# Nine-layer graph attention network with dense encoder and decoder

A Trainium2 kernel in raw Bass, and a series of changes to it. Each change is traced through the code, then its result is given.

`build_counts` turns the edge list into a resident matrix `counts` of pair counts: VectorE makes one-hot columns for blocks of 20 destinations, TensorE multiplies them into PSUM, and ScalarE stores 2c - 1. If the edges do not fit the windows, `whole` is 0 and a second path streams the counts from DRAM. `network` runs an encoder over five chunks of 625 nodes, nine attention layers and a decoder. Each layer walks 125 slots, five chunks of 25 tiles: ScalarE and VectorE form attention weights in a ring, TensorE accumulates them against `hidden`, and the next layer's features and maxima are woven into fixed slots. Every engine follows its own program, and counting semaphores order them.

## The inputs

The reference program's inputs, by name, type and shape:

~~~text
x: float32 [3125, 128]
src: int32 [53125]
dst: int32 [53125]
L0_gnn_enc_W: float32 [3, 128, 128]
L0_gnn_enc_b: float32 [3, 128]
L0_gnn_conv_W: float32 [9, 128, 128]
L0_gnn_conv_att_src: float32 [9, 128]
L0_gnn_conv_att_dst: float32 [9, 128]
L0_gnn_conv_b: float32 [9, 128]
L0_gnn_dec_W: float32 [3, 128, 128]
L0_gnn_dec_b: float32 [3, 128]
~~~

## The kernel

This version passes the check below. Parts that the changes do not touch are left out, as marked.

~~~python
import concourse.bass as bass
from concourse import mybir
from collections import namedtuple
from contextlib import ExitStack
F32 = mybir.dt.float32
I32 = mybir.dt.int32
U32 = mybir.dt.uint32
I16 = mybir.dt.int16
BF16 = mybir.dt.bfloat16
ALU = mybir.AluOpType
ACT = mybir.ActivationFunctionType
AX = mybir.AxisListType.X
NODES, FEAT, EDGES, LAYERS = 3125, 128, 53125, 9
SLOPE, LN_EPS, SOFTMAX_EPS = 0.2, 1e-5, 1e-16
LANES = 125
TILES = NODES // LANES
CHUNKS = 5
PER = TILES // CHUNKS
WIDE = PER * LANES
GRAIN = 25
ROWS = EDGES // GRAIN
ROWS_PER_LANE = ROWS // LANES
EDGES_PER_LANE = EDGES // LANES
BLOCK = 20
BLOCKS = -(-NODES // BLOCK)
TURN = 4
LAST_BASE = NODES - BLOCK
LAST_NEW = NODES - BLOCK * (BLOCKS - 1)
HALF = 80
WINDOW = 512
FETCHED = WINDOW - BLOCK
PASSES = WINDOW // 128
CODES = BLOCK * TILES
SHIFT = 12
NOWHERE = (1 << SHIFT) - 1
RING = 4
LEAD = 3
SLOTS = TILES * CHUNKS
TINY = 2.0 ** -64
HUGE = 2.0 ** 64
def gat_program(nc, x, src, dst, enc_W, enc_b, conv_W, att_src, att_dst, conv_b, dec_W, dec_b, out):
    packed_d = nc.dram_tensor("packed_d", [EDGES + FETCHED], I32, kind="Internal").ap()
    firsts_d = nc.dram_tensor("firsts_d", [ROWS], F32, kind="Internal").ap()
    windows_d = nc.dram_tensor("windows_d", [ROWS, FETCHED], I32, kind="Internal").ap()
    counts_d = nc.dram_tensor("counts_d", [LANES, TILES, BLOCKS * BLOCK], F32, kind="Internal").ap()
    overlapping = bass.AP(tensor=packed_d.tensor, offset=0, ap=[[GRAIN, ROWS], [1, FETCHED]])
    top = ExitStack()
    with top:
        def sb(name, shape, dt=F32, stack=top):
            return stack.enter_context(nc.sbuf_tensor(name, shape, dt))
        def sem(name):
            return top.enter_context(nc.semaphore(name))
        ident = sb("ident", [128, 128])
        att_cols = sb("att_cols", [128, LAYERS, 2])
        whole = sb("whole", [1, 1], I32)
        whole_ready = sem("whole_ready")
        psum = top.enter_context(nc.psum_tensor("psum", [128, 8, 512], F32))
        resident = ExitStack()
        with resident:
            counts = sb("counts", [LANES, TILES, NODES], I16, resident)
            build_counts(nc, src, dst, conv_W, att_src, att_dst, packed_d, firsts_d, windows_d,
                         overlapping, counts, ident, att_cols, whole, whole_ready, psum, sem)
            network(nc, x, enc_W, enc_b, conv_W, conv_b, dec_W, dec_b, out, counts, None, ident, att_cols,
                    whole, whole_ready, psum, sem)
        build_counts_of_any(nc, src, dst, counts_d, whole, whole_ready, psum, lambda name: sem("any_" + name))
        network(nc, x, enc_W, enc_b, conv_W, conv_b, dec_W, dec_b, out, None, counts_d, ident, att_cols,
                whole, whole_ready, psum, lambda name: sem("any_" + name))
def taken(engine, whole, whole_ready, when):
    engine.wait_ge(whole_ready, 1)
    return engine.If(engine.value_load(whole[0:1, 0:1], min_val=0, max_val=1) == when)
def build_counts(nc, src, dst, conv_W, att_src, att_dst, packed_d, firsts_d, windows_d,
                 overlapping, counts, ident, att_cols, whole, whole_ready, psum, sem):
    scope = ExitStack()
    with scope:
        def sb(name, shape, dt=F32, stack=scope):
            return stack.enter_context(nc.sbuf_tensor(name, shape, dt))
        edges = sb("edges", [LANES, 2, EDGES_PER_LANE], I32)
        packed = sb("packed", [LANES, EDGES_PER_LANE], I32)
        firsts = sb("firsts", [LANES, ROWS_PER_LANE])
        all_firsts = sb("all_firsts", [HALF, ROWS])
        below = sb("below", [HALF, ROWS], BF16)
        base_i = sb("base_i", [HALF, 2], I32)
        base = sb("base", [HALF, 2])
        rows_below = sb("rows_below", [HALF, 2])
        own_code = sb("own_code", [HALF, 2])
        held = sb("held", [HALF, 2])
        ones = sb("window_ones", [HALF, 1])
        first_row = sb("first_row", [HALF, 2], U32)
# ... lines 89 to 127 left out
        def _(sp):
# ... lines 129 to 138 left out
            sp.dma_start(packed_d[0:EDGES].rearrange("(p j) -> p j", p=LANES), packed[:, :]).then_inc(packed_out, 16)
            sp.dma_start(packed_d[EDGES:EDGES + FETCHED].rearrange("(a j) -> a j", a=1), beyond).then_inc(packed_out, 16)
            sp.wait_ge(firsts_in, 16)
            sp.dma_start(all_firsts[:, :], firsts_d.rearrange("(a j) -> a j", a=1).broadcast_to([HALF, ROWS])).then_inc(firsts_in, 16)
            sp.wait_ge(packed_out, 32)
            sp.dma_start(windows_d[:, :], overlapping).then_inc(windows_out, 16)
        @block.gpsimd
        def _(pool):
            nc.gpsimd.iota(base_i[:, :], [[BLOCK * HALF, 2]], base=0, channel_multiplier=BLOCK).then_inc(pool_setup, 1)
            nc.gpsimd.memset(beyond, NOWHERE << SHIFT).then_inc(pool_setup, 1)
            nc.gpsimd.iota(iota_i[:, :], [[1, CODES]], base=0, channel_multiplier=0,
                           allow_small_or_imprecise_dtypes=True).then_inc(pool_setup, 1)
            nc.gpsimd.iota(lane_numbers[:, :, :], [[1, LANES], [0, PASSES]], base=0, channel_multiplier=0,
                           allow_small_or_imprecise_dtypes=True).then_inc(pool_setup, 1)
            nc.gpsimd.memset(ident[:, :], 0.0).then_inc(pool_setup, 1)
            pool.wait_ge(pool_setup, 5)
# ... lines 155 to 162 left out
            for k in range(2):
                nc.gpsimd.indirect_dma_start(
                    out=window[:, k, 0:FETCHED], out_offset=None, in_=windows_d[:, :],
                    in_offset=bass.IndirectOffsetOnAxis(ap=first_row[:, k:k + 1], axis=0)).then_inc(window_in[k], 16)
            for k in range(2):
                pool.wait_ge(window_in[k], 16)
        @block.vector
        def _(dve):
            done = [0]
            def link(ins):
                done[0] += 1
                ins.then_inc(step, 1)
                dve.wait_ge(step, done[0])
            dve.wait_ge(edges_in, 32)
            nc.vector.tensor_copy(firsts[:, :], edges[:, 1, :].rearrange("p (r g) -> p r g", g=GRAIN)[:, :, 0]).then_inc(firsts_ready, 1)
            nc.vector.scalar_tensor_tensor(out=packed[:, :], in0=edges[:, 1, :], scalar=float(1 << SHIFT), in1=edges[:, 0, :],
                                           op0=ALU.mult, op1=ALU.add).then_inc(packed_ready, 1)
            dve.wait_ge(pool_setup, 1)
            link(nc.vector.tensor_copy(base[:, :], base_i[:, :]))
# ... lines 182 to 185 left out
            for k in range(2):
                link(nc.vector.tensor_scalar(below[:, :], all_firsts[:, :], base[:, k:k + 1], None, ALU.is_lt, ALU.add,
                                             accum_out=rows_below[:, k:k + 1]))
            nc.vector.tensor_scalar(first_row[:, :], rows_below[:, :], -1.0, 0.0, ALU.add, ALU.max).then_inc(first_row_ready, 1)
            dve.wait_ge(step, done[0])
            nc.vector.memset(product[:, :], 0.0).then_inc(att_step, 1)
            dve.wait_ge(att_step, 1)
            dve.wait_ge(weights_in, 48)
            for l in range(LAYERS):
                for k in range(2):
                    nc.vector.tensor_tensor_reduce(out=product[:, :], in0=weights[:, l, :], in1=att[:, k, l, :], scale=1.0, scalar=0.0,
                                                   op0=ALU.mult, op1=ALU.add,
                                                   accum_out=att_cols[:, l, k:k + 1]).then_inc(att_step, 1)
                    dve.wait_ge(att_step, 2 * l + k + 2)
# ... lines 200 to 202 left out
            flat = window[:, :, :].rearrange("p k w -> p (k w)")
            link(nc.vector.tensor_scalar(tile_i[:, :], flat, NOWHERE, None, ALU.bitwise_and))
            link(nc.vector.tensor_copy(src_f[:, :], tile_i[:, :]))
            link(nc.vector.tensor_scalar(tile_i[:, :], src_f[:, :], 0.5, 1.0 / LANES, ALU.add, ALU.mult))
            link(nc.vector.tensor_copy(tile_f[:, :], tile_i[:, :]))
            link(nc.vector.scalar_tensor_tensor(out=lane_f[:, :], in0=tile_f[:, :], scalar=-float(LANES), in1=src_f[:, :], op0=ALU.mult, op1=ALU.add))
            link(nc.vector.tensor_scalar(wrong[:, :], lane_f[:, :], 0.0, None, ALU.is_lt))
            link(nc.vector.tensor_tensor(tile_f[:, :], tile_f[:, :], wrong[:, :], ALU.subtract))
            nc.vector.scalar_tensor_tensor(out=lane_f[:, :], in0=wrong[:, :], scalar=float(LANES), in1=lane_f[:, :], op0=ALU.mult, op1=ALU.add).then_inc(split_ready, 1)
            dve.wait_ge(split_ready, 1)
            link(nc.vector.tensor_scalar(tile_i[:, :], flat, SHIFT, None, ALU.logical_shift_right))
            for k in range(2):
                half = slice(WINDOW * k, WINDOW * (k + 1))
                link(nc.vector.tensor_scalar(code_f[:, half], tile_i[:, half], base[:, k:k + 1], float(TILES), ALU.subtract, ALU.mult))
            nc.vector.tensor_tensor(code_f[:, :], code_f[:, :], tile_f[:, :], ALU.add).then_inc(split_ready, 1)
            dve.wait_ge(split_ready, 2)
            link(nc.vector.memset(ones[:, :], 1.0))
            for k in range(2):
                half = slice(WINDOW * k, WINDOW * (k + 1))
                link(nc.vector.tensor_scalar(tile_f[:, half], code_f[:, half], own_code[:, k:k + 1], None, ALU.is_ge))
                link(nc.vector.scalar_tensor_tensor(out=tile_f[:, half], in0=code_f[:, half], scalar=float(CODES), in1=tile_f[:, half],
                                                    op0=ALU.is_lt, op1=ALU.mult))
            nc.vector.tensor_reduce(out=held[:, :], in_=tile_f[:, :].rearrange("p (k w) -> p k w", k=2), axis=AX,
                                    op=ALU.add).then_inc(held_ready, 1)
            dve.wait_ge(held_summed, 1)
            link(nc.vector.tensor_reduce(out=held[0:1, 0:1], in_=psum[0:1, 6, 0:2], axis=AX, op=ALU.add))
            nc.vector.tensor_scalar(whole[:, :], held[0:1, 0:1], float(EDGES + NODES), None, ALU.is_equal).then_inc(whole_ready, 1)
            dve.wait_ge(turned_copied, 2)
            def one_hots(b, odd):
                if not isinstance(b, int) or b > 1:
                    dve.wait_ge(hot_used, PASSES * b - PASSES)
                at = slice(b, b + 1) if isinstance(b, int) else bass.ds(b, 1)
                nc.vector.tensor_tensor(lane_hot[:, odd, :, :], lane_numbers[:, :, :], lane_t[:, at, :].broadcast_to([128, LANES, PASSES]),
                                        ALU.is_equal).then_inc(hot_ready, 1)
                for j in range(PASSES):
                    nc.vector.tensor_scalar(code_hot[:, odd, j, :], iota_i[:, :], code_t[:, j, at], None, ALU.is_equal).then_inc(hot_ready, 1)
            for b in range(TURN):
                one_hots(b, b % 2)
            with dve.Fori(1, BLOCKS // TURN) as turn:
                for b in range(TURN):
                    one_hots(TURN * turn + b, b % 2)
            for b in range(BLOCKS // TURN * TURN, BLOCKS):
                one_hots(b, b % 2)
        @block.tensor
        def _(pe):
            pe.wait_ge(pool_setup, 6)
            for n, part in enumerate((lane_f, code_f)):
                pe.wait_ge(split_ready, n + 1)
                for j in range(PASSES):
                    for k in range(2):
                        at = WINDOW * k + 128 * j
                        last = nc.tensor.transpose(psum[:, 2 * n + j // 2, 256 * (j % 2) + HALF * k:256 * (j % 2) + HALF * (k + 1)],
                                                   part[:, at:at + 128], ident[0:HALF, 0:HALF])
                last.then_inc(turned, 1)
            pe.wait_ge(held_ready, 1)
            nc.tensor.matmul(psum[0:1, 6, 0:2], ones[:, :], held[:, :], start=True, stop=True).then_inc(held_summed, 1)
            def count(b, odd):
                for j in range(PASSES):
                    pe.wait_ge(hot_ready, (PASSES + 1) * b + j + 2)
                    last = nc.tensor.matmul(psum[0:LANES, 4 + odd, 0:CODES], lane_hot[:, odd, :, j], code_hot[:, odd, j, :],
                                            start=j == 0, stop=j == PASSES - 1)
                    last.then_inc(hot_used, 1)
# ... lines 265 to 273 left out
        def _(act):
            for n, part in enumerate((lane_t, code_t)):
                act.wait_ge(turned, n + 1)
                columns_first = part[:, :, :].rearrange("p c j -> p j c") if part is lane_t else part[:, :, :]
                nc.scalar.activation(columns_first.rearrange("p (a b) c -> p a b c", a=2),
                                     psum[:, 2 * n:2 * n + 2, :].rearrange("p a (b c) -> p a b c", b=2)[:, :, :, 0:2 * HALF],
                                     ACT.Copy).then_inc(turned_copied, 1)
            def store(bank, at, first_dst, dsts, number):
                act.wait_ge(hot_used, number * PASSES)
                nc.scalar.activation(counts[:, :, at].rearrange("p t i -> p i t"),
                                     psum[0:LANES, bank, first_dst * TILES:(first_dst + dsts) * TILES].rearrange("p (i t) -> p i t", t=TILES),
                                     ACT.Copy, scale=2.0, bias=-1.0).then_inc(block_stored, 1)
# ... lines 286 to 289 left out
def build_counts_of_any(nc, src, dst, counts_d, whole, whole_ready, psum, sem):
    scope = ExitStack()
    with scope:
        def sb(name, shape, dt=F32):
            return scope.enter_context(nc.sbuf_tensor("any_" + name, shape, dt))
        COLUMNS = EDGES_PER_LANE + TILES
# ... lines 296 to 316 left out
        def _(sp):
            with taken(sp, whole, whole_ready, 0):
                sp.dma_start(dst_i[:, 0:EDGES_PER_LANE], dst.rearrange("(p j) -> p j", p=LANES)).then_inc(edges_in, 16)
                sp.dma_start(src_i[:, 0:EDGES_PER_LANE], src.rearrange("(p j) -> p j", p=LANES)).then_inc(edges_in, 16)
                with sp.Fori(0, BLOCKS) as b:
                    sp.wait_ge(block_copied, b + 1)
                    sp.dma_start(counts_d[:, :, bass.ds(BLOCK * b, BLOCK)], block_counts[:, :, :]).then_inc(block_stored, 16)
                sp.wait_ge(block_stored, 16 * BLOCKS)
        @block.gpsimd
        def _(pool):
            with taken(pool, whole, whole_ready, 0):
                for ends in (src_i, dst_i):
                    nc.gpsimd.iota(ends[:, EDGES_PER_LANE:COLUMNS], [[LANES, TILES]], base=0, channel_multiplier=1).then_inc(loops_set, 1)
                nc.gpsimd.iota(iota_i[:, :], [[1, CODES]], base=0, channel_multiplier=0,
                               allow_small_or_imprecise_dtypes=True).then_inc(loops_set, 1)
        @block.vector
        def _(dve):
            with taken(dve, whole, whole_ready, 0):
                done = [0]
                def link(ins):
                    done[0] += 1
                    ins.then_inc(step, 1)
                    dve.wait_ge(step, done[0])
                dve.wait_ge(edges_in, 32)
                dve.wait_ge(loops_set, 3)
# ... lines 342 to 350 left out
                def one_hots(j):
                    at = slice(j, j + 1) if isinstance(j, int) else bass.ds(j, 1)
                    nc.vector.tensor_scalar(lane_hot[:, :], iota_i[:, 0:LANES], lane_f[:, at], None, ALU.is_equal).then_inc(hot_ready, 1)
                    nc.vector.tensor_scalar(code_hot[:, :], iota_i[:, :], code_f[:, at], None, ALU.is_equal).then_inc(hot_ready, 1)
                def one_block(b):
                    if not isinstance(b, int):
                        dve.wait_ge(hot_used, COLUMNS * b)
                        nc.vector.tensor_scalar(code_f[:, :], code_f[:, :], float(CODES), None, ALU.subtract).then_inc(step, 1)
                        dve.wait_ge(step, b + done[0])
                    one_hots(0)
                    with dve.Fori(1, COLUMNS) as j:
                        dve.wait_ge(hot_used, COLUMNS * b + j)
                        one_hots(j)
                one_block(0)
# ... lines 365 to 367 left out
        def _(pe):
            def add_column(b, j):
                pe.wait_ge(hot_ready, 2 * (COLUMNS * b + j) + 2)
                fixed = isinstance(j, int)
                nc.tensor.matmul(psum[0:LANES, 4, 0:CODES], lane_hot[:, :], code_hot[:, :], start=fixed and j == 0,
                                 stop=fixed and j > 0, skip_group_check=True).then_inc(hot_used, 1)
            def one_block(b):
                if not isinstance(b, int):
                    pe.wait_ge(block_copied, b)
                add_column(b, 0)
                with pe.Fori(1, COLUMNS - 1) as j:
                    add_column(b, j)
                add_column(b, COLUMNS - 1)
# ... lines 381 to 385 left out
        def _(act):
            def one_block(b):
                act.wait_ge(hot_used, COLUMNS * b + COLUMNS)
                if not isinstance(b, int):
                    act.wait_ge(block_stored, 16 * b)
                nc.scalar.activation(block_counts[:, :, :].rearrange("p t i -> p i t"),
                                     psum[0:LANES, 4, 0:CODES].rearrange("p (i t) -> p i t", t=TILES),
                                     ACT.Copy, scale=2.0, bias=-1.0).then_inc(block_copied, 1)
            with taken(act, whole, whole_ready, 0):
                one_block(0)
                with act.Fori(1, BLOCKS) as b:
                    one_block(b)
def network(nc, x, enc_W, enc_b, conv_W, conv_b, dec_W, dec_b, out, counts, counts_d, ident, att_cols,
            whole, whole_ready, psum, sem):
    scope = ExitStack()
    with scope:
        streamed = counts is None
        when = 0 if streamed else 1
        def sb(name, shape, dt=F32):
            return scope.enter_context(nc.sbuf_tensor("any_" + name if streamed else name, shape, dt))
# ... lines 406 to 474 left out
        denom_step = sem("denom_step")
        denom_ready = sem("denom_ready")
        sigmoid_ready = sem("sigmoid_ready")
        result_ready = sem("result_ready")
        block = scope.enter_context(nc.Block())
        SUMS, FINISH, START = 0, 4, 5
        PER_BANK = 512 // LANES
        def piece(bank, i, n=LANES):
            return psum[0:n, bank + i // PER_BANK, LANES * (i % PER_BANK):LANES * (i % PER_BANK) + LANES]
        def sums(even_odd, i, a=0, b=FEAT + 1):
            at = (FEAT + 1) * (i % 3)
            return psum[0:LANES, SUMS + 2 * even_odd + i // 3, at + a:at + b]
        def fresh(second, i, a, b):
            n = 3 - i
            return psum[0:LANES, FINISH + 2 * second + i, 0:n * (FEAT + 2)].rearrange("p (t f) -> p t f", f=FEAT + 2)[:, :, a:b]
        HELD_BACK = PER
        EARLY = TILES - HELD_BACK
        def maxima(ahead, c, first=0, end=TILES):
            return [(ahead, c, t) for t in range(first, end)]
        def in_slots(last_layer):
            own = maxima(0, 1, EARLY) + maxima(0, 2) + maxima(0, 3) + maxima(0, 4)
            done = TILES * (CHUNKS - 1) - 9
            slots = [[] for _ in range(SLOTS)]
            for k, m in enumerate(own):
                slots[k * done // len(own)].append(m)
            if not last_layer:
                for k, m in enumerate(maxima(1, 0, 0, EARLY)):
                    slots[done + 2 + k * (SLOTS - 3 - done) // EARLY].append(m)
            return slots
        AT_END = [maxima(1, 1, 0, 2), maxima(1, 1, 2, 11), maxima(1, 0, EARLY), maxima(1, 1, 11, 14), maxima(1, 1, 14, EARLY)]
        BEFORE_LAYERS = [(0, to, t) for t in range(TILES) for to in (0, 1) if to == 0 or t < EARLY]
        DENOMINATORS, ADD_X = 0, 15
        NEXT_PE, NEXT_ACT = (4, 7, 8, 9, 10, 11), (1, 1, 2, 2, 3, 5, 6, 12, 13, 14)
        DECODER_PE, DECODER_ACT = (4, 7, 10, 13), (1, 1, 2, 2, 3, 5, 5, 8, 8, 11, 11, 14, 14)
        TURN_MAX, COLUMNS, SPREAD, ROWS = 17, 18, (19, 20, 21), TILES - 1 - LEAD
        ENCODER = sorted(((c, stage) for c in range(CHUNKS) for stage in range(5)), key=lambda cs: (2 * cs[0] + cs[1], cs[0]))
        def dense_number(c, stage):
            return [cs for cs in ENCODER if 1 <= cs[1] <= 3].index((c, stage))
        def maxed_at(l, m):
            ahead, c, t = m
            k = following(l) if ahead else l
            return maxed[parity(k, c)], TILES * alike_before(k, c) + t + 1
        node_rows = lambda c: slice(c * WIDE, (c + 1) * WIDE)
        @block.sync
        def _(sp):
            with taken(sp, whole, whole_ready, when):
                for c in range(CHUNKS):
                    sp.dma_start(x_all[:, PER * c:PER * (c + 1), :],
                                 x[node_rows(c), :].rearrange("(t p) f -> p t f", p=LANES)).then_inc(x_in[c], 16)
                sp.dma_start(enc_w, enc_W.rearrange("k i n -> i k n")).then_inc(consts_in, 16)
                sp.dma_start(enc_bias[:, :], enc_b.rearrange("k f -> f k"), allow_slow_non_contiguous=True).then_inc(consts_in, 16)
                sp.dma_start(dec_bias[:, :], dec_b.rearrange("k f -> f k"), allow_slow_non_contiguous=True).then_inc(consts_in, 16)
                sp.dma_start(conv_bias[:, :], conv_b.rearrange("k f -> f k"), allow_slow_non_contiguous=True).then_inc(consts_in, 16)
                def load_tile(tile, loaded, used, count, c, t):
                    sp.wait_ge(used, count)
                    sp.dma_start(tile[:, :], counts_d[:, t, chunk_columns(c)]).then_inc(loaded, 16)
                def load_maxima(l, these, before):
                    for m in these:
                        used, count = maxed_at(l, before) if before else (ones_set, 1)
                        load_tile(max_tile, max_tile_in, used, count, m[1], m[2])
                        before = m
                    return before
                def stream_layer(l):
                    last_layer = isinstance(l.number, int)
                    before = (0, 1, EARLY - 1)
                    for slot, these in enumerate(in_slots(last_layer)):
                        before = load_maxima(l, these, before)
                        load_tile(weigh_tile, weigh_tile_in, tile_used, TILES + SLOTS * l.number + slot, *divmod(slot, TILES))
                        if last_layer and slot % TILES == TILES - 1:
                            c = slot // TILES
                            if c:
                                store_result(c - 1)
                            load_x(c)
                    if not last_layer:
                        load_maxima(l, sum(AT_END, []), before)
                def load_weights(k):
                    at = slice(k, k + 1) if isinstance(k, int) else bass.ds(k, 1)
                    sp.dma_start(weights[:, 0:FEAT], conv_W[at, :, :].rearrange("l k n -> (l k) n")).then_inc(weights_in, 16)
                    sp.dma_start(weights[:, FEAT:FEAT + 2], att_cols[:, at, :].rearrange("p l a -> p (l a)")).then_inc(weights_in, 16)
                def load_x(c):
                    sp.dma_start(x_chunk.rearrange("p (t f) -> p t f", f=FEAT),
                                 x[node_rows(c), :].rearrange("(t p) f -> p t f", p=LANES)).then_inc(x_again, 16)
                def store_result(c):
                    sp.wait_ge(result_ready, c + 1)
                    sp.dma_start(out[node_rows(c), :].rearrange("(t p) f -> p t f", p=LANES),
                                 result.rearrange("p (t f) -> p t f", f=FEAT)).then_inc(stored, 16)
                load_weights(0)
# ... lines 562 to 584 left out
        def _(pool):
            with taken(pool, whole, whole_ready, when):
                nc.gpsimd.memset(hidden[:, 0, :, FEAT:FEAT + 1], 1.0).then_inc(ones_set, 1)
                nc.gpsimd.memset(hidden[:, 1, :, FEAT:FEAT + 1], 1.0).then_inc(ones_set, 1)
                pool.wait_ge(tile_used, SLOTS * (LAYERS - 1) + TILES)
                nc.gpsimd.memset(one_row, 1.0).then_inc(ones_set, 1)
        @block.vector
        def _(dve):
            with taken(dve, whole, whole_ready, when):
                ln = [0]
                def link(ins):
                    ln[0] += 1
                    ins.then_inc(ln_step, 1)
                    dve.wait_ge(ln_step, ln[0])
# ... lines 599 to 605 left out
                link(last)
                nc.vector.tensor_scalar(spread[:, 0, :], moments[:, :, 1], LN_EPS, None, ALU.add).then_inc(variance_ready, 1)
                dve.wait_ge(root_ready, 1)
                link(nc.vector.reciprocal(spread[:, 2, :], spread[:, 1, :]))
# ... lines 610 to 613 left out
                def normalise(c):
                    if c > 1:
                        dve.wait_ge(nodes_turned, c - 1)
                    for i in range(PER):
                        t = PER * c + i
                        last = nc.vector.tensor_scalar(nodes[c % 2][:, i, :], x_all[:, t, :], moments[:, t, 0:1],
                                                       spread[:, 1, t:t + 1], ALU.subtract, ALU.mult)
                    last.then_inc(nodes_ready, 1)
                maxima_taken = [0]
                def take_max(l, m, layers_before=None):
# ... lines 624 to 639 left out
                    else:
                        dve.wait_ge(done, count - 1)
                        ins = nc.vector.scalar_tensor_tensor(out=own, in0=code, scalar=al_s, in1=own, op0=ALU.min, op1=ALU.max)
                    ins.then_inc(done, 1)
                def columns(l, c):
                    g = step_number(l, c)
                    first = isinstance(g, int) and g == 0
                    dve.wait_ge(largest_turned, g + 1)
                    nc.vector.tensor_reduce(out=peak[:, 0:4], in_=psum[0:LANES, START, 0:4 * LANES].rearrange("p (i s) -> p i s", s=LANES),
                                            axis=AX, op=ALU.max).then_inc(col_step, 1)
                    nc.vector.tensor_reduce(out=peak[:, 4:5], in_=psum[0:LANES, START + 1, 0:LANES],
                                            axis=AX, op=ALU.max).then_inc(col_step, 1)
                    al_d = al[:, l.second, tile_range(c), 1]
                    if not first:
                        dve.wait_ge(rows_spread, 3 * g)
                    dve.wait_ge(col_step, 5 * g + 2)
                    nc.vector.tensor_scalar(row_cols[:, 0, :], peak[:, :], HUGE, None, ALU.mult).then_inc(col_step, 1)
                    dve.wait_ge(col_step, 5 * g + 3)
                    nc.vector.tensor_tensor(z_col[:, :], row_cols[:, 0, :], al_d, ALU.add).then_inc(col_step, 1)
                    dve.wait_ge(col_step, 5 * g + 4)
                    nc.vector.tensor_scalar(z_col[:, :], z_col[:, :], 0.0, (1 - SLOPE) / SLOPE, ALU.max, ALU.mult).then_inc(col_step, 1)
                    dve.wait_ge(col_step, 5 * g + 5)
                    nc.vector.tensor_tensor(z_col[:, :], z_col[:, :], row_cols[:, 0, :], ALU.add).then_inc(col_done, 1)
                    dve.wait_ge(col_done, g + 1)
                    nc.vector.tensor_scalar(row_cols[:, 1, :], z_col[:, :], SLOPE, None, ALU.mult).then_inc(cols_ready, 1)
                def exponent(l, c, t):
                    g = step_number(l, c)
                    if t == 0:
                        dve.wait_ge(rows_ready, g + 1)
                    dve.wait_ge(distance_ready, TILES * g + t + 1)
                    slot = ring[0:LANES, (TILES * c + t) % RING, :]
                    nc.vector.scalar_tensor_tensor(out=slot, in0=bent_row[:, parity(l, c), :], scalar=al_fifth[:, l.second, t:t + 1],
                                                   in1=slot, op0=ALU.subtract, op1=ALU.min).then_inc(exponent_ready, 1)
                def weigh(l, c, t):
                    g = step_number(l, c)
                    dve.wait_ge(exp_ready, TILES * g + t + 1)
                    slot = ring[0:LANES, (TILES * c + t) % RING, :]
                    if streamed:
                        dve.wait_ge(weigh_tile_in, 16 * (TILES * g + t) + 16)
                    code = weigh_tile[:, :] if streamed else counts[:, t, chunk_columns(c)]
                    nc.vector.scalar_tensor_tensor(out=slot, in0=code, scalar=1.0, in1=slot,
                                                   op0=ALU.add, op1=ALU.mult).then_inc(weight_ready, 1)
                def denominators(l, c):
                    g = step_number(l, c)
# ... lines 684 to 693 left out
                def add_x(c):
                    dve.wait_ge(sigmoid_ready, c + 1)
                    dve.wait_ge(x_again, 16 * c + 16)
                    nc.vector.tensor_tensor(result, result, x_chunk, ALU.add).then_inc(result_ready, 1)
                def layer(l):
                    last_layer = isinstance(l.number, int)
# ... lines 700 to 740 left out
        def _(pe):
            with taken(pe, whole, whole_ready, when):
                def turn_nodes(f, rows_read=None, second=0):
                    pe.wait_ge(nodes_ready, f + 1)
                    if rows_read is not None:
                        pe.wait_ge(rows_ready, rows_read)
                    for i in range(PER):
                        last = nc.tensor.transpose(piece(FINISH + 2 * second, i, 128), nodes[second][:, i, :], ident[0:LANES, 0:LANES])
                    last.then_inc(nodes_turned, 1)
                def dense(w, copied, second=0):
                    copied()
                    bank, x_t = FINISH + 2 * second, feats[second]
                    nc.tensor.matmul(psum[:, bank, 0:4 * LANES], w, x_t[:, 0:4 * LANES], start=True, stop=True)
                    nc.tensor.matmul(psum[:, bank + 1, 0:LANES], w, x_t[:, 4 * LANES:WIDE], start=True, stop=True).then_inc(dense_ready, 1)
                def make_hidden(f, k, first, frees_ring=False, second=0):
                    if first:
                        pe.wait_ge(weights_in, 32 * k + 32)
                    for i in range(PER):
                        at = (FEAT + 2) * (i % 3)
                        last = nc.tensor.matmul(psum[0:LANES, FINISH + 2 * second + i // 3, at:at + FEAT + 2],
                                                feats[second][:, LANES * i:LANES * (i + 1)],
                                                weights[:, :], start=True, stop=True)
                        if i == 0 and frees_ring:
                            last.then_inc(tile_used, TILES // CHUNKS)
                        if i < PER - 1:
                            yield
                    last.then_inc(hidden_mm, 1)
                    yield
                def run(parts):
                    for _ in parts:
                        pass
                pe.wait_ge(consts_in, 64)
                for c, stage in ENCODER:
                    if stage == 0:
                        if c > 1:
                            pe.wait_ge(hidden_ready, c - 1)
                        turn_nodes(c, second=c % 2)
                    elif stage == 1:
                        dense(enc_w[:, 0, :], lambda: pe.wait_ge(feats_ready, c + 1), c % 2)
                    elif stage < 4:
                        dense(enc_w[:, stage - 1, :], lambda: pe.wait_ge(dense_copied, dense_number(c, stage - 1) + 1), c % 2)
                    else:
                        pe.wait_ge(dense_copied, dense_number(c, 3) + 1)
                        run(make_hidden(c, 0, c == 0, frees_ring=True, second=c % 2))
                def turn_largest(l, c):
                    g = step_number(l, c)
                    pe.wait_ge(*maxed_at(l, (0, c, TILES - 1)))
                    if not (isinstance(g, int) and g == 0):
                        pe.wait_ge(rows_ready, g)
                    if isinstance(l.number, int) and l.number == LAYERS - 1:
                        if c > 1:
                            pe.wait_ge(sigmoid_ready, c - 1)
                        pe.wait_ge(hidden_ready, CHUNKS * LAYERS)
                    else:
                        pe.wait_ge(hidden_ready, CHUNKS * (l.number + 1) + max(c - 1, 0))
                    for i in range(PER):
                        last = nc.tensor.transpose(piece(START, i), largest[:, parity(l, c), LANES * i:LANES * (i + 1)], ident[0:LANES, 0:LANES])
                    last.then_inc(largest_turned, 1)
                def spread_rows(l, c):
                    g = step_number(l, c)
                    pe.wait_ge(cols_ready, g + 1)
                    for q in range(2 * PER):
                        last = nc.tensor.transpose(piece(START, q), row_cols[:, q // PER, q % PER:q % PER + 1].broadcast_to([LANES, LANES]),
                                                   ident[0:LANES, 0:LANES])
                        if q % PER_BANK == PER_BANK - 1 or q == 2 * PER - 1:
                            last.then_inc(rows_spread, 1)
                            yield
                def add_tile(l, c, t):
                    g = step_number(l, c)
                    pe.wait_ge(weight_ready, TILES * g + t + 1)
                    if t == 0:
                        pe.wait_ge(nodes_ready, g + CHUNKS - 1)
                    for i in range(PER):
                        last = nc.tensor.matmul(sums(parity(l, c), i), ring[0:LANES, (TILES * c + t) % RING, LANES * i:LANES * (i + 1)],
                                                hidden[0:LANES, l.second, t, :], start=t == 0 and i % 3 == 0, stop=t == TILES - 1,
                                                skip_group_check=True)
                    last.then_inc(tile_used, 1)
                def rows_used(l, c):
                    return step_number(l, min(c + 1, CHUNKS - 1)) + 1
                def finish_next(l, c):
                    f = step_number(following(l), c)
                    turn_nodes(f, rows_used(l, c))
                    yield
                    pe.wait_ge(feats_ready, f + 1)
                    yield from make_hidden(f, l.number + 1, c == 0)
# ... lines 826 to 870 left out
        def _(act):
            with taken(act, whole, whole_ready, when):
                def copy_features(func, bias, copied, second):
                    bank = FINISH + 2 * second
                    nc.scalar.activation(feats[second][:, 0:4 * LANES], psum[:, bank, 0:4 * LANES], func, bias=bias)
                    yield
                    nc.scalar.activation(feats[second][:, 4 * LANES:WIDE], psum[:, bank + 1, 0:LANES], func, bias=bias).then_inc(copied, 1)
                    yield
                def copy_feats(f, bias, second=0):
                    act.wait_ge(nodes_turned, f + 1)
                    yield from copy_features(ACT.Relu, bias, feats_ready, second)
                def copy_dense(number, func, bias, second=0):
                    act.wait_ge(dense_ready, number + 1)
                    yield from copy_features(func, bias, dense_copied, second)
                def copy_hidden(k, c, second=0):
# ... lines 886 to 901 left out
                    yield
                def run(parts):
                    for _ in parts:
                        pass
# ... lines 906 to 929 left out
                def distance(l, c, t):
                    slot = TILES * c + t
                    act.wait_ge(tile_used, TILES + SLOTS * l.number + max(slot - RING + 1, 0))
                    if t == 0:
                        act.wait_ge(rows_ready, step_number(l, c) + 1)
                    nc.scalar.activation(ring[0:LANES, (TILES * c + t) % RING, :], top_row[:, :], ACT.Identity,
                                         bias=al_minus[:, l.second, t:t + 1]).then_inc(distance_ready, 1)
                def clamp(l, c, t):
                    g = step_number(l, c)
                    act.wait_ge(exponent_ready, TILES * g + t + 1)
                    slot = ring[0:LANES, (TILES * c + t) % RING, :]
                    nc.scalar.activation(slot, slot, ACT.Relu).then_inc(clamped, 1)
                def exp(l, c, t):
                    g = step_number(l, c)
                    act.wait_ge(clamped, TILES * g + t + 1)
                    slot = ring[0:LANES, (TILES * c + t) % RING, :]
                    nc.scalar.activation(slot, slot, ACT.Exp, scale=-1.0).then_inc(exp_ready, 1)
                def divide(l, c):
                    g = step_number(l, c)
                    act.wait_ge(denom_ready, g + 1)
                    act.wait_ge(nodes_turned, g + CHUNKS)
                    for i in range(PER):
                        last = nc.scalar.activation(node_major[:, i, :], sums(parity(l, c), i, 0, FEAT), ACT.Copy, scale=denom[:, i:i + 1])
                        if i < PER - 1:
                            yield
                    last.then_inc(nodes_ready, 1)
                    yield
                def finish_next(l, c):
                    yield from divide(l, c)
                    yield from copy_feats(step_number(following(l), c), conv_bias[:, bass.ds(l.number, 1)])
                    yield from copy_hidden(following(l), c)
# ... lines 961 to 1002 left out
FIRST, LAST = Layer(0, 0, 0), Layer(LAYERS - 1, 0, LAYERS // 2)
def following(l):
    return Layer(l.number + 1, 1 - l.second, l.pair + l.second)
def step_number(l, c):
    return CHUNKS * l.number + c
def parity(l, c):
    return (CHUNKS * l.second + c) % 2
def alike_before(l, c):
    return CHUNKS * l.pair + (CHUNKS * l.second + c) // 2
def tile_range(c):
    return slice(PER * c, PER * (c + 1))
def chunk_columns(c):
    return slice(WIDE * c, WIDE * (c + 1))
_INS = ["x", "src", "dst", "L0_gnn_enc_W", "L0_gnn_enc_b", "L0_gnn_conv_W", "L0_gnn_conv_att_src",
        "L0_gnn_conv_att_dst", "L0_gnn_conv_b", "L0_gnn_dec_W", "L0_gnn_dec_b"]
def kernel(**inputs):
# ... lines 1019 to 1024 left out
    for name in _INS:
        a = _np.ascontiguousarray(inputs[name])
        arrays[f"in_{name}"] = a
        args.append(nc.dram_tensor(f"in_{name}", a.shape, _mybir.dt.from_np(a.dtype), kind="ExternalInput").ap())
    args.append(nc.dram_tensor("out_0", (NODES, FEAT), F32, kind="ExternalOutput").ap())
# ... lines 1030 to 1034 left out
~~~

## The check

Each version is built for the chip and then run in the instruction-level simulator with its race detector on. The run must end, and the outputs must be finite and agree with the reference within bounds. A version can fail by a data race (a PSUM bank conflict among them), a semaphore race, a deadlock, NaN or inf, wrong values, a read of memory that it has not written, or a refusal by the build. The simulator fills memory that was never written with NaN and refuses most reads of bytes that still belong to an earlier tile.

## Change 1, to the kernel above

~~~diff
--- before.py
+++ after.py
@@ -6,6 +6,7 @@
 I32 = mybir.dt.int32
 U32 = mybir.dt.uint32
 I16 = mybir.dt.int16
+I8 = mybir.dt.int8
 BF16 = mybir.dt.bfloat16
 ALU = mybir.AluOpType
 ACT = mybir.ActivationFunctionType
@@ -33,9 +34,10 @@
 CODES = BLOCK * TILES
 SHIFT = 12
 NOWHERE = (1 << SHIFT) - 1
-RING = 4
+RING = 6
 LEAD = 3
 SLOTS = TILES * CHUNKS
+MOST = 64
 TINY = 2.0 ** -64
 HUGE = 2.0 ** 64
 def gat_program(nc, x, src, dst, enc_W, enc_b, conv_W, att_src, att_dst, conv_b, dec_W, dec_b, out):
@@ -57,7 +59,7 @@
         psum = top.enter_context(nc.psum_tensor("psum", [128, 8, 512], F32))
         resident = ExitStack()
         with resident:
-            counts = sb("counts", [LANES, TILES, NODES], I16, resident)
+            counts = sb("counts", [LANES, TILES, NODES], I8, resident)
             build_counts(nc, src, dst, conv_W, att_src, att_dst, packed_d, firsts_d, windows_d,
                          overlapping, counts, ident, att_cols, whole, whole_ready, psum, sem)
             network(nc, x, enc_W, enc_b, conv_W, conv_b, dec_W, dec_b, out, counts, None, ident, att_cols,
@@ -222,8 +224,15 @@
                 link(nc.vector.tensor_scalar(tile_f[:, half], code_f[:, half], own_code[:, k:k + 1], None, ALU.is_ge))
                 link(nc.vector.scalar_tensor_tensor(out=tile_f[:, half], in0=code_f[:, half], scalar=float(CODES), in1=tile_f[:, half],
                                                     op0=ALU.is_lt, op1=ALU.mult))
-            nc.vector.tensor_reduce(out=held[:, :], in_=tile_f[:, :].rearrange("p (k w) -> p k w", k=2), axis=AX,
-                                    op=ALU.add).then_inc(held_ready, 1)
+            dst_at = tile_i[:, :].rearrange("p (k w) -> p k w", k=2)
+            in_block = tile_f[:, :].rearrange("p (k w) -> p k w", k=2)
+            later = lane_f[:, :].rearrange("p (k w) -> p k w", k=2)
+            dve.wait_ge(turned, 1)
+            link(nc.vector.tensor_tensor(later[:, :, 0:FETCHED - MOST + 1], dst_at[:, :, MOST - 1:FETCHED], dst_at[:, :, 0:FETCHED - MOST + 1], ALU.is_gt))
+            link(nc.vector.tensor_tensor(in_block[:, :, 0:FETCHED - MOST + 1], in_block[:, :, 0:FETCHED - MOST + 1], later[:, :, 0:FETCHED - MOST + 1], ALU.mult))
+            link(nc.vector.tensor_tensor(later[:, :, 0:FETCHED - 1], dst_at[:, :, 1:FETCHED], dst_at[:, :, 0:FETCHED - 1], ALU.is_lt))
+            link(nc.vector.tensor_tensor(in_block[:, :, 0:FETCHED - 1], in_block[:, :, 0:FETCHED - 1], later[:, :, 0:FETCHED - 1], ALU.subtract))
+            nc.vector.tensor_reduce(out=held[:, :], in_=in_block, axis=AX, op=ALU.add).then_inc(held_ready, 1)
             dve.wait_ge(held_summed, 1)
             link(nc.vector.tensor_reduce(out=held[0:1, 0:1], in_=psum[0:1, 6, 0:2], axis=AX, op=ALU.add))
             nc.vector.tensor_scalar(whole[:, :], held[0:1, 0:1], float(EDGES + NODES), None, ALU.is_equal).then_inc(whole_ready, 1)
@@ -506,7 +515,7 @@
         DENOMINATORS, ADD_X = 0, 15
         NEXT_PE, NEXT_ACT = (4, 7, 8, 9, 10, 11), (1, 1, 2, 2, 3, 5, 6, 12, 13, 14)
         DECODER_PE, DECODER_ACT = (4, 7, 10, 13), (1, 1, 2, 2, 3, 5, 5, 8, 8, 11, 11, 14, 14)
-        TURN_MAX, COLUMNS, SPREAD, ROWS = 17, 18, (19, 20, 21), TILES - 1 - LEAD
+        TURN_MAX, COLUMNS, SPREAD, ROWS = 17, 18, (18, 19, 20), TILES - 1 - LEAD
         ENCODER = sorted(((c, stage) for c in range(CHUNKS) for stage in range(5)), key=lambda cs: (2 * cs[0] + cs[1], cs[0]))
         def dense_number(c, stage):
             return [cs for cs in ENCODER if 1 <= cs[1] <= 3].index((c, stage))
@@ -537,6 +546,7 @@
                 def stream_layer(l):
                     last_layer = isinstance(l.number, int)
                     before = (0, 1, EARLY - 1)
+                    sp.wait_ge(*maxed_at(l, (0, 0, TILES - 1)))
                     for slot, these in enumerate(in_slots(last_layer)):
                         before = load_maxima(l, these, before)
                         load_tile(weigh_tile, weigh_tile_in, tile_used, TILES + SLOTS * l.number + slot, *divmod(slot, TILES))
~~~

The change stores `counts` as int8, adds a per-destination edge limit `MOST` to the `held` sum, sets `RING` to 6, moves `SPREAD` one slot earlier and adds a wait in `stream_layer`. Two things are to be checked: whether every value stored in `counts` fits int8 when `whole` is 1, and whether `spread_rows` in slot 18 gets `cols_ready` without needing later PE work.

`store` writes 2c - 1 for a pair count c through `scale=2.0, bias=-1.0`, so the least value is -1. Each `in_block` entry starts as 0 or 1, and the new lines only lower it: `later` clears entry i when entry i + 63 has no larger destination, and each descent subtracts 1. `whole` is 1 only if the total is `float(EDGES + NODES)`, so nothing was lowered. Destinations then ascend with at most 63 edges each; with the self loop c is at most 64, and 127 fits int8. `lane_f` is reused only behind `dve.wait_ge(turned, 1)`.

`cols_ready` is raised by the last instruction of `columns`, slot 18 on the DVE. `columns` needs `largest_turned`, from PE slot 17, and `rows_spread` at 3 * g, from earlier steps. Distances run at most `LEAD` = 3 ahead; `distance` for tile 21 waits for 21 - 6 + 1 = 16 tiles of the chunk, numbers 0 to 15, which PE adds before slot 18. No later PE work enters. Both `peak` reductions precede `cols_ready`, so the transposes overwrite banks already read.

Verdict: it passes the check.

Result: the version passed the check.

## Change 2, to the kernel above

~~~diff
--- before.py
+++ after.py
@@ -493,7 +493,7 @@
             return [(ahead, c, t) for t in range(first, end)]
         def in_slots(last_layer):
             own = maxima(0, 1, EARLY) + maxima(0, 2) + maxima(0, 3) + maxima(0, 4)
-            done = TILES * (CHUNKS - 1) - 9
+            done = TILES * (CHUNKS - 1) - 10
             slots = [[] for _ in range(SLOTS)]
             for k, m in enumerate(own):
                 slots[k * done // len(own)].append(m)
~~~

The change lowers `done` in `in_slots` by one, which respaces a layer's own maxima and the first maxima of the next layer over the slots. Two things are to be checked: whether each chunk's last `take_max` comes before the `turn_largest` that waits for it, and whether next-layer maxima from slot 92 on overwrite only `largest` columns already turned and read only finished `al` values.

`own` has 80 entries and `done` is 90, so entry k goes to slot k * 90 // 80. The last maxima of chunks 1 to 4 are k = 4, 29, 54 and 79, in slots 4, 32, 60 and 88. `turn_largest` for chunk c stands at `TURN_MAX` = 17 in chunk c - 1: slots 17, 42, 67 and 92. Each set is complete before its turn.

Next-layer tile k goes to slot 92 + k * 32 // 20, ending at 122. By `parity`, that layer's chunk 0 shares a half of `largest` with this layer's chunk 3. On the DVE, `columns` for chunk 3, in slot 68, has already passed `dve.wait_ge(largest_turned, g + 1)`, so the half is free.

The eighth entry of `NEXT_ACT` is 12, so next-layer `al` of chunks 0 to 3 arrives in slots 37, 62, 87 and 112. Their first tiles, 0, 5, 10 and 15, are read in slots 92, 100, 108 and 116, four or more slots after those copies. Tiles 15 to 19, the closest to their copy, occupy 116, 117, 119, 120 and 122, the slots that `done` = 91 also gives.

Verdict: it passes the check.

Result: the version passed the check.

## Change 3, on top of change 1

~~~diff
--- before.py
+++ after.py
@@ -791,7 +791,7 @@
                         dense(enc_w[:, stage - 1, :], lambda: pe.wait_ge(dense_copied, dense_number(c, stage - 1) + 1), c % 2)
                     else:
                         pe.wait_ge(dense_copied, dense_number(c, 3) + 1)
-                        run(make_hidden(c, 0, c == 0, frees_ring=True, second=c % 2))
+                        make_hidden(c, 0, c == 0, frees_ring=True, second=c % 2)
                 def turn_largest(l, c):
                     g = step_number(l, c)
                     pe.wait_ge(*maxed_at(l, (0, c, TILES - 1)))
~~~

The change replaces `run(make_hidden(...))` in the last encoder stage of the PE program with a direct call of `make_hidden` using the same arguments. Two things are to be checked: whether that stage still issues the layer-0 matmuls and the `hidden_mm` increments that follow them, and whether `tile_used` still reaches `TILES` before `distance` first waits on it.

`make_hidden` contains `yield`, so it is a generator function. Calling it only builds a generator object; its body runs when something iterates it, which `run` did with `for _ in parts`. The bare call discards the object. The stage therefore emits `pe.wait_ge(dense_copied, ...)` and nothing else: no wait on `weights_in`, no matmuls, and no `last.then_inc(hidden_mm, 1)`.

By its sort key, `ENCODER` reaches (0, 4), then (1, 2), then (2, 0). At (2, 0) PE executes `pe.wait_ge(hidden_ready, c - 1)` with c = 2, for a count of 1. `hidden_ready` counts chunks that ACT has copied from these matmuls, and ACT starts a chunk's copy only after `hidden_mm` has counted its matmuls. No issued instruction makes that increment, so ACT stays parked, `hidden_ready` stays at 0, and PE stays at (2, 0).

`tile_used` is a second fault. The five `frees_ring` increments of `TILES // CHUNKS` = 5 made the 25 that `distance` first awaits, and all five are lost. PE stops in the encoder first, before any attention layer. The program deadlocks.

Verdict: it deadlocks.

Result: the version deadlocked.

~~~text
DeadlockException: Deadlock detected!
simulate(): machine quiescent with 30 timeline(s) still parked — deadlock:
  core 0 I-12217: parked on SemWait { wait: SyncWait { sync_type: semaphore, id: 142, ant_name: Some("hidden_ready"), wait_mode: sem_ge_imm, wait_value: Some(1), wait_reg: None }, receive_overhead_ns: 12 }
  core 0 I-18386: parked on SemWait { wait: SyncWait { sync_type: semaphore, id: 141, ant_name: Some("hidden_mm"), wait_mode: sem_ge_imm, wait_value: Some(1), wait_reg: None }, receive_overhead_ns: 8 }
  core 0 I-18387: parked on DeviceAcquire { device: Engine { engine: Activation, component: WAIT_STAGE }, role: OTHER, parts: DeviceParts { mask: 65535, mode: 0 } }
  core 0 I-18389: parked on DeviceAcquire { device: Engine { engine: Activation, component: WAIT_STAGE }, role: OTHER, parts: DeviceParts { mask: 65535, mode: 0 } }
[cut]
~~~
